# Running the tail of the expert-block loop under nested run-time conditions on the real block count

A Trainium2 kernel in Tile, reviewed for correctness before it was run.

## The reference

~~~python
import numpy as np
import jax
import jax.numpy as jnp
def _softmax(x, axis=-1):
    return jax.nn.softmax(x, axis=axis)
def _gelu(x):
    return jax.nn.gelu(x, approximate=True)
def _silu(x):
    return jax.nn.silu(x)
def _sigmoid(x):
    return jax.nn.sigmoid(x)
def _layernorm(x, axis=-1, eps=1e-05):
    m = jnp.mean(x, axis=axis, keepdims=True)
    v = jnp.var(x, axis=axis, keepdims=True)
    return (x - m) / jnp.sqrt(v + eps)
def _scatter_add(tgt, idx, src, axis=0):
    return tgt.at[idx].add(src)
def _segment_sum(src, seg, n):
    return jax.ops.segment_sum(src, seg, n)
kernel_name = 'mk_adaln_d1_jaxref_r4_f00bca'
def setup_inputs(seed: int=0):
    np.random.seed(seed)
    _w = jnp.asarray
    def _L0_attn_setup():
        import jax, jax.numpy as jnp
        import numpy as np
        EPS = 1e-08
        def _combine(c1, c2):
            a1, b1 = c1
            a2, b2 = c2
            return (a1 * a2, a2 * b1 + b2)
        key = jax.random.key(seed)
        ks = jax.random.split(key, 5)
        B, S, D = (4, 512, 256)
        H = 2 * D
        x = jax.random.normal(ks[0], (B, S, D), dtype=jnp.float32)
        rms_scale = jnp.ones((D,), dtype=jnp.float32)
        split_scale = jax.random.uniform(ks[1], (D,), dtype=jnp.float32)
        W_K = jax.random.normal(ks[2], (D, H), dtype=jnp.float32) * D ** (-0.5)
        W_ugg = jax.random.normal(ks[3], (D, 3 * H), dtype=jnp.float32) * D ** (-0.5)
        W_out = jax.random.normal(ks[4], (H, D), dtype=jnp.float32) * H ** (-0.5)
        return {'x': x, 'rms_scale': rms_scale, 'split_scale': split_scale, 'W_K': W_K, 'W_ugg': W_ugg, 'W_out': W_out}
    _L0_attn_in = _L0_attn_setup()
    def _L0_ffn_setup():
        import jax, jax.numpy as jnp
        import numpy as np
        N_EMBED = 256
        FFN_HIDDEN = 1024
        NUM_EXPERTS = 8
        TOP_K = 2
        key = jax.random.key(seed)
        ks = jax.random.split(key, 8)
        d, f, E = (N_EMBED, FFN_HIDDEN, NUM_EXPERTS)
        s_d = 1.0 / np.sqrt(d)
        s_f = 1.0 / np.sqrt(f)
        return {'x': jax.random.normal(ks[0], (2, 512, d), dtype=jnp.float32), 'Wg': jax.random.uniform(ks[1], (d, E), jnp.float32, -s_d, s_d), 'bg': jax.random.uniform(ks[2], (E,), jnp.float32, -s_d, s_d), 'W1': jax.random.uniform(ks[3], (E, d, f), jnp.float32, -s_d, s_d), 'b1': jax.random.uniform(ks[4], (E, f), jnp.float32, -s_d, s_d), 'W2': jax.random.uniform(ks[5], (E, f, d), jnp.float32, -s_f, s_f), 'b2': jax.random.uniform(ks[6], (E, d), jnp.float32, -s_f, s_f)}
    _L0_ffn_in = _L0_ffn_setup()
    _L0_c = _w((lambda *s: np.random.randn(*s).astype(np.float32) * 0.05)(4, 256))
    _L0_wmod = _w((lambda *s: np.random.randn(*s).astype(np.float32) * 0.05)(256, 6 * 256) * 256 ** (-0.5))
    _d = {'L0_attn_x': _L0_attn_in['x'], 'L0_attn_rms_scale': _L0_attn_in['rms_scale'], 'L0_attn_split_scale': _L0_attn_in['split_scale'], 'L0_attn_W_K': _L0_attn_in['W_K'], 'L0_attn_W_ugg': _L0_attn_in['W_ugg'], 'L0_attn_W_out': _L0_attn_in['W_out'], 'L0_ffn_Wg': _L0_ffn_in['Wg'], 'L0_ffn_bg': _L0_ffn_in['bg'], 'L0_ffn_W1': _L0_ffn_in['W1'], 'L0_ffn_b1': _L0_ffn_in['b1'], 'L0_ffn_W2': _L0_ffn_in['W2'], 'L0_ffn_b2': _L0_ffn_in['b2'], 'L0_c': _L0_c, 'L0_wmod': _L0_wmod}
    _x0 = _d['L0_attn_x']
    _d['L0_attn_x'] = jax.random.normal(jax.random.fold_in(jax.random.key(seed), 1), (4, 1024, 256), dtype=_x0.dtype)
    del _x0
    return _d
def reference(L0_attn_x, L0_attn_rms_scale, L0_attn_split_scale, L0_attn_W_K, L0_attn_W_ugg, L0_attn_W_out, L0_ffn_Wg, L0_ffn_bg, L0_ffn_W1, L0_ffn_b1, L0_ffn_W2, L0_ffn_b2, L0_c, L0_wmod):
    def _L0_attn_ref(x, rms_scale, split_scale, W_K, W_ugg, W_out):
        import jax, jax.numpy as jnp
        import numpy as np
        EPS = 1e-08
        def _combine(c1, c2):
            a1, b1 = c1
            a2, b2 = c2
            return (a1 * a2, a2 * b1 + b2)
        B, S, D = x.shape
        residual = x
        norm = jnp.linalg.norm(x, axis=-1, keepdims=True) * D ** (-0.5)
        xn = rms_scale * x / (norm + EPS) * split_scale
        K = jax.nn.sigmoid(xn @ W_K)
        u, g_in, g_out = jnp.split(xn @ W_ugg, 3, axis=-1)
        u = u * jax.nn.sigmoid(g_in) * (1.0 - K)
        g_out = jax.nn.sigmoid(g_out)
        Kshift = jnp.concatenate([jnp.zeros_like(K[:, :1]), K[:, :-1]], axis=1)
        _, outputs = jax.lax.associative_scan(_combine, (Kshift, u), axis=1)
        y = outputs * g_out @ W_out
        return y + residual
    def _L0_ffn_ref(x, Wg, bg, W1, b1, W2, b2):
        import jax, jax.numpy as jnp
        import numpy as np
        N_EMBED = 256
        FFN_HIDDEN = 1024
        NUM_EXPERTS = 8
        TOP_K = 2
        gate_scores = jax.nn.softmax(x @ Wg + bg, axis=-1)
        topk_scores, topk_idx = jax.lax.top_k(gate_scores, TOP_K)
        topk_scores = topk_scores / (jnp.sum(topk_scores, axis=-1, keepdims=True) + 1e-08)
        onehot = jax.nn.one_hot(topk_idx, NUM_EXPERTS, dtype=x.dtype)
        combine_w = jnp.einsum('bsk,bske->bse', topk_scores, onehot)
        output = jnp.zeros_like(x)
        for e in range(NUM_EXPERTS):
            h = jax.nn.gelu(x @ W1[e] + b1[e])
            y = h @ W2[e] + b2[e]
            output = output + y * combine_w[..., e:e + 1]
        return output
    x = L0_attn_x
    mod = (_silu(L0_c) @ L0_wmod).reshape(L0_c.shape[0], 6, 1, -1)
    sa, ca, ga, sb, cb, gb = (mod[:, 0], mod[:, 1], mod[:, 2], mod[:, 3], mod[:, 4], mod[:, 5])
    ga = (2 * (ga >= 0) - 1) * jnp.maximum(jnp.abs(ga), 0.25)
    gb = (2 * (gb >= 0) - 1) * jnp.maximum(jnp.abs(gb), 0.25)
    h = _layernorm(x, axis=-1) * (1 + ca) + sa
    x = x + ga * _L0_attn_ref(h, L0_attn_rms_scale, L0_attn_split_scale, L0_attn_W_K, L0_attn_W_ugg, L0_attn_W_out)
    h = _layernorm(x, axis=-1) * (1 + cb) + sb
    x = x + gb * _L0_ffn_ref(h, L0_ffn_Wg, L0_ffn_bg, L0_ffn_W1, L0_ffn_b1, L0_ffn_W2, L0_ffn_b2)
    return x
_drawn_inputs = setup_inputs
def setup_inputs(seed=0):
    import zlib
    import numpy as np
    out = dict(_drawn_inputs(seed))
    spreads = {'L0_attn_rms_scale': (1.0, 0.6)}
    factors = {'L0_attn_split_scale': 4.433,
     'L0_attn_W_K': 8.0,
     'L0_ffn_bg': 8.0,
     'L0_ffn_b1': 25.42,
     'L0_ffn_b2': 8.0}
    for name, (base, spread) in spreads.items():
        noise = np.random.default_rng([zlib.crc32(name.encode()), seed]).standard_normal(out[name].shape)
        drawn = base * np.exp(spread * noise) if base else spread * noise
        out[name] = jnp.asarray(drawn.astype(out[name].dtype))
    for name, factor in factors.items():
        out[name] = (out[name] * factor).astype(out[name].dtype)
    return out
~~~

## The kernel before

This version passed the check below.

~~~python
from contextlib import ExitStack
import concourse.bass as bass
import concourse.tile as tile
from concourse import mybir
from concourse.bass import IndirectOffsetOnAxis, ds, ts
from concourse.masks import make_identity
from concourse._compat import with_exitstack
F32 = mybir.dt.float32
I32 = mybir.dt.int32
AF = mybir.ActivationFunctionType
ALU = mybir.AluOpType
AX = mybir.AxisListType
PSUM = bass.MemoryType.PSUM
SP = mybir.EngineType.SP
@with_exitstack
def tile_adaln_block(
    ctx: ExitStack,
    tc: tile.TileContext,
    x: bass.AP,
    rms_scale: bass.AP,
    split_scale: bass.AP,
    W_K: bass.AP,
    W_ugg: bass.AP,
    W_out: bass.AP,
    Wg: bass.AP,
    bg: bass.AP,
    W1: bass.AP,
    b1: bass.AP,
    W2: bass.AP,
    b2: bass.AP,
    c: bass.AP,
    wmod: bass.AP,
    out: bass.AP,
):
    nc = tc.nc
    P = 128
    B, S, D = x.shape
    H = W_out.shape[0]
    E, _, F = W1.shape
    T = B * S
    KC = D // P
    HC = H // P
    FC = F // P
    NT = S // P
    TB = 512
    NB = S // TB
    NCH = T // TB
    TPB = TB // P
    TK = 256
    HK = TK // P
    LN_EPS = 1e-5
    RMS_EPS = 1e-8
    TOPK_EPS = 1e-8
    FAR = float(1 << 20)
    NJ = (2 * T + E * (TK - 1)) // TK
    BPE = T // TK
    NE = 8
    EARLY_B = 2
    assert NE <= (2 * EARLY_B * S - E * (TK - 1)) // TK
    dram = ctx.enter_context(tc.tile_pool(name="dram", bufs=1, space=bass.MemoryType.DRAM))
    hx = dram.tile([T, 2 * D], F32, tag="hx", name="hx")
    n_places = E * T + TK
    lists = dram.tile([n_places, 2], I32, tag="lists", name="lists")
    rows = dram.tile([B, 6, D], F32, tag="rows", name="rows")
    b1d = dram.tile([E, P, FC], F32, tag="b1d", name="b1d")
    out_rows = out.rearrange("b s d -> (b s) d")
    const = ctx.enter_context(tc.tile_pool(name="const", bufs=1))
    apool = ctx.enter_context(tc.tile_pool(name="attn", bufs=1))
    deep = ctx.enter_context(tc.tile_pool(name="deep", bufs=2))
    work = ctx.enter_context(tc.tile_pool(name="work", bufs=3))
    small = ctx.enter_context(tc.tile_pool(name="small", bufs=2))
    xpool = ctx.enter_context(tc.tile_pool(name="blocks", bufs=2))
    ps_tr = ctx.enter_context(tc.tile_pool(name="ps_tr", bufs=2, space=PSUM))
    ps_mm = ctx.enter_context(tc.tile_pool(name="ps_mm", bufs=4, space=PSUM))
    ps_y = ctx.enter_context(tc.tile_pool(name="ps_y", bufs=2, space=PSUM))
    order = ctx.enter_context(ExitStack())
    order.enter_context(
        tc.manual_schedule(
            engines={
                mybir.EngineType.PE, mybir.EngineType.DVE, mybir.EngineType.Pool,
                mybir.EngineType.Activation, mybir.EngineType.SP,
            }
        )
    )
    wk_sb = apool.tile([P, KC, H], F32, tag="wk", name="wk_sb")
    wu_sb = apool.tile([P, KC, 3 * H], F32, tag="wu", name="wu_sb")
    wo_sb = apool.tile([P, HC, D], F32, tag="wo", name="wo_sb")
    kts = [
        [apool.tile([P, TB + 1], F32, tag=f"kt{i}{hc}", name=f"kt{i}{hc}") for hc in range(HC)]
        for i in range(NB)
    ]
    ends = [apool.tile([P, TB], F32, tag=f"s{hc}", name=f"s{hc}") for hc in range(HC)]
    X = {}
    def load_x(c_: int, eng):
        xb = deep.tile([P, TPB, D], F32, tag="x", name=f"x_{c_}", bufs=5)
        b, i = divmod(c_, NB)
        src = x[b].rearrange("(n p) d -> p n d", p=P)
        eng.dma_start(out=xb, in_=src[:, ts(i, TPB), :])
        X[c_] = {"x": xb}
    setup_ctx = ctx.enter_context(ExitStack())
    setup = setup_ctx.enter_context(tc.tile_pool(name="setup", bufs=1))
    c_sb = setup.tile([B, D], F32, tag="c", name="c_sb")
    wmod_sb = setup.tile([P, KC, 6 * D], F32, tag="wmod", name="wmod_sb")
    b1_sb = setup.tile([E * FC, P], F32, tag="b1", name="b1_sb")
    rms_sb = setup.tile([P, KC], F32, tag="rms", name="rms_sb")
    split_sb = setup.tile([P, KC], F32, tag="split", name="split_sb")
    rs_sb = const.tile([P, KC], F32, tag="rs", name="rs_sb")
    wg_sb = const.tile([P, KC, E], F32, tag="wg", name="wg_sb")
    bg_sb = const.tile([P, E], F32, tag="bg", name="bg_sb")
    wmod_r = wmod.rearrange("(k p) m -> p k m", p=P)
    wu_r = W_ugg.rearrange("(k p) h -> p k h", p=P)
    nc.sync.dma_start(out=c_sb, in_=c)
    load_x(0, nc.scalar)
    nc.sync.dma_start(out=wmod_sb[:, :, : 2 * D], in_=wmod_r[:, :, : 2 * D])
    nc.sync.dma_start(out=wmod_sb[:, :, 2 * D :], in_=wmod_r[:, :, 2 * D :])
    nc.sync.dma_start(out=wk_sb, in_=W_K.rearrange("(k p) h -> p k h", p=P))
    for g in (1, 0, 2):
        nc.sync.dma_start(out=wu_sb[:, :, ts(g, H)], in_=wu_r[:, :, ts(g, H)])
    load_x(1, nc.sync)
    nc.sync.dma_start(out=wo_sb, in_=W_out.rearrange("(c p) d -> p c d", p=P))
    load_x(2, nc.sync)
    ident = const.tile([P, P], F32, tag="ident", name="ident")
    make_identity(nc, ident)
    ones = const.tile([P, P], F32, tag="ones", name="ones")
    nc.gpsimd.memset(ones, 1.0)
    before = const.tile([P, P], F32, tag="before", name="before")
    nc.gpsimd.affine_select(
        before, ones, [[1, P]], ALU.is_gt, 0.0, base=0, channel_multiplier=-1
    )
    rank_of = const.tile([P, NT, E], F32, tag="rank_of", name="rank_of")
    head = const.tile([P, E], F32, tag="head", name="head")
    for e in range(E):
        nc.gpsimd.memset(rank_of[:, :, e : e + 1], float(E - e))
        nc.gpsimd.memset(head[:, e : e + 1], float(e * T))
    again = const.tile([P, E, NT], F32, tag="again", name="again")
    nc.gpsimd.memset(again, 1.0)
    nc.gpsimd.memset(again[:, :, 0:1], 0.0)
    count = const.tile([P, E], F32, tag="count", name="count")
    nc.gpsimd.memset(count, 0.0)
    token = const.tile([P, NT], F32, tag="token", name="token")
    nc.gpsimd.iota(
        token, [[P, NT]], base=0, channel_multiplier=1, allow_small_or_imprecise_dtypes=True
    )
    number = const.tile([P, NJ], F32, tag="number", name="number")
    nc.gpsimd.iota(
        number, [[1, NJ]], base=0, channel_multiplier=0, allow_small_or_imprecise_dtypes=True
    )
    for hc in range(HC):
        nc.gpsimd.memset(kts[0][hc][:, 0:1], 0.0)
    n_pre = n_places // P
    pre = setup.tile([P, n_pre, 2], I32, tag="pre", name="pre")
    nc.gpsimd.memset(pre, 0)
    nc.gpsimd.iota(pre[:, :, 0], [[1, n_pre]], base=0, channel_multiplier=n_pre % P)
    expo = const.tile([P, 2, TPB], F32, tag="expo", name="expo")
    nc.gpsimd.memset(expo[:, 0, :], -0.5)
    nc.gpsimd.memset(expo[:, 1, :], 0.5)
    def clamp_gate(g, what: str):
        shape = [g.shape[0], D]
        size = setup.tile(shape, F32, tag="size", name=f"size{what}")
        sign = setup.tile(shape, F32, tag="sign", name=f"sign{what}")
        nc.vector.tensor_scalar(size, g, -1.0, 0.25, ALU.mult, ALU.max)
        nc.vector.tensor_max(size, size, g)
        nc.vector.tensor_scalar(sign, g, 0.0, 2.0, ALU.is_ge, ALU.mult)
        nc.vector.scalar_tensor_tensor(g, sign, -1.0, size, ALU.add, ALU.mult)
    def stats(xb, what: str):
        st = small.tile([P, TPB, 6], F32, tag="st", name=f"st_{what}")
        mv = small.tile([P, TPB, 2], F32, tag="mv", name=f"mv_{what}", bufs=4)
        rstd = small.tile([P, TPB], F32, tag="rstd", name=f"rstd_{what}", bufs=4)
        for n in range(TPB):
            nc.vector.bn_stats(st[:, n, :], xb[:, n, :])
        for n in range(TPB):
            nc.vector.bn_aggr(mv[:, n, :], st[:, n, :])
        nc.vector.tensor_scalar_add(rstd, mv[:, :, 1], LN_EPS)
        nc.gpsimd.tensor_tensor(rstd, rstd, expo[:, 0, :], ALU.pow)
        return mv, rstd
    def modulated(dst, xb, st, scale, shift, n):
        mv, rstd = st
        nc.vector.scalar_tensor_tensor(
            dst[:, n, :], xb[:, n, :], mv[:, n, 0:1], scale, ALU.subtract, ALU.mult
        )
        nc.vector.scalar_tensor_tensor(
            dst[:, n, :], dst[:, n, :], rstd[:, n : n + 1], shift, ALU.mult, ALU.add
        )
    sc = setup.tile([B, D], F32, tag="sc", name="sc")
    nc.scalar.activation(sc, c_sb, AF.Sigmoid)
    nc.vector.tensor_mul(sc, sc, c_sb)
    scT = setup.tile([P, KC, B], F32, tag="scT", name="scT")
    pt = ps_tr.tile([P, TB], F32, tag="tr", name="pt_c")
    for k in range(KC):
        nc.tensor.transpose(pt[:, k * B : (k + 1) * B], sc[:, ts(k, P)], ident[:B, :B])
    nc.vector.tensor_copy(scT.rearrange("p k b -> p (k b)"), pt[:, : KC * B])
    scB = setup.tile([P, KC, P], F32, tag="scB", name="scB")
    nc.vector.tensor_copy(scB, scT[:, :, 0:1].broadcast_to((P, KC, P)))
    mda = deep.tile([P, 2, D], F32, tag="mda", name="mda_0")
    mdf = deep.tile([P, 3, D], F32, tag="mdf", name="mdf_0")
    X[0]["stats"] = stats(X[0]["x"], "a0")
    def first_rows(i: int):
        w = min(TB, 5 * D - i * TB)
        pm = ps_mm.tile([P, TB], F32, tag="mm", name=f"pm0_{i}")
        for k in range(KC):
            nc.tensor.matmul(
                pm[:, :w],
                lhsT=scB[:, k, :],
                rhs=wmod_sb[:, k, ds(i * TB, w)],
                start=(k == 0),
                stop=(k == KC - 1),
            )
        return pm
    pm = first_rows(0)
    nc.vector.tensor_scalar_add(mda[:, 1, :], pm[:, D:], 1.0)
    nc.scalar.copy(mda[:, 0, :], pm[:, :D])
    pm = first_rows(1)
    nc.scalar.copy(mdf[:, 0:2, :].rearrange("p r d -> p (r d)"), pm)
    pm = first_rows(2)
    nc.scalar.activation(mdf[:, 2, :], pm[:, :D], AF.Identity, bias=ones[:, 0:1])
    rows_sb = setup.tile([B, 6, D], F32, tag="rows_sb", name="rows_sb")
    for i in range(6 * D // TB):
        pm = ps_mm.tile([P, TB], F32, tag="mm", name=f"pm_{i}")
        for k in range(KC):
            nc.tensor.matmul(
                pm[:B, :],
                lhsT=scT[:, k, :],
                rhs=wmod_sb[:, k, ts(i, TB)],
                start=(k == 0),
                stop=(k == KC - 1),
            )
        nc.scalar.copy(rows_sb[:, 2 * i : 2 * i + 2, :].rearrange("b r d -> b (r d)"), pm[:B, :])
    with nc.allow_non_contiguous_dma(reason="a few hundred elements, once"):
        nc.scalar.dma_start(out=rms_sb, in_=rms_scale.rearrange("(k p) -> p k", p=P))
        nc.scalar.dma_start(out=split_sb, in_=split_scale.rearrange("(k p) -> p k", p=P))
    def other_loads():
        nc.scalar.dma_start(out=b1_sb, in_=b1.rearrange("e (c p) -> (e c) p", p=P))
        nc.scalar.dma_start(out=wg_sb, in_=Wg.rearrange("(k p) e -> p k e", p=P))
        nc.scalar.dma_start(out=bg_sb, in_=bg.rearrange("(o e) -> o e", o=1).broadcast_to((P, E)))
    def other_rows():
        for j in (1, 4):
            nc.vector.tensor_scalar_add(rows_sb[:, j, :], rows_sb[:, j, :], 1.0)
        for j in (2, 5):
            clamp_gate(rows_sb[:, j, :], f"r{j}")
        nc.sync.dma_start(out=rows, in_=rows_sb)
        nc.vector.tensor_single_scalar(pre[:, :, 0], pre[:, :, 0], P - 1, ALU.bitwise_and)
        b1T = setup.tile([P, E, FC], F32, tag="b1T", name="b1T")
        pb = ps_tr.tile([P, TB], F32, tag="tr", name="pt_b1")
        nc.tensor.transpose(pb[:, : E * FC], b1_sb, ident[: E * FC, : E * FC])
        nc.vector.tensor_copy(b1T.rearrange("p e c -> p (e c)"), pb[:, : E * FC])
        nc.scalar.dma_start(out=lists.rearrange("(p r) c -> p r c", p=P), in_=pre)
        with nc.allow_non_contiguous_dma(reason="rows of 32 bytes, once"):
            nc.scalar.dma_start(out=b1d.rearrange("e p c -> p e c"), in_=b1T)
    MDA, MDF = {0: mda}, {0: mdf}
    def load_mda(b: int):
        if b < B:
            MDA[b] = deep.tile([P, 2, D], F32, tag="mda", name=f"mda_{b}")
            nc.sync.dma_start(out=MDA[b], in_=rows[b : b + 1, :2, :].broadcast_to((P, 2, D)))
    def load_mdf(b: int):
        if b < B:
            MDF[b] = deep.tile([P, 3, D], F32, tag="mdf", name=f"mdf_{b}")
            nc.sync.dma_start(out=MDF[b], in_=rows[b : b + 1, 2:5, :].broadcast_to((P, 3, D)))
    hx_stores, hx_gates, x1_stores = [], [], []
    def store_gb(b: int):
        hx_gates.append(
            nc.scalar.dma_start(
                out=hx[ts(b, S), D:], in_=rows[b, 5:6, :].broadcast_to((S, D))
            )
        )
    def wide_row(row):
        return row.unsqueeze(1).broadcast_to((P, TPB, D))
    WO = {}
    def scale_out(b: int):
        WO[b] = deep.tile([P, HC, D], F32, tag="wob", name=f"wo_{b}", bufs=1)
        nc.vector.tensor_mul(
            WO[b], wo_sb, MDF[b][:, 0, :].unsqueeze(1).broadcast_to((P, HC, D))
        )
    def a_stats(c_):
        X[c_]["stats"] = stats(X[c_]["x"], f"a{c_}")
    def a_mod(c_):
        h = deep.tile([P, TPB, D], F32, tag="h", name=f"h_{c_}")
        u = work.tile([P, TPB, D], F32, tag="u", name=f"u_{c_}", bufs=1)
        X[c_].update(h=h, u=u)
        md = MDA[c_ // NB]
        for n in range(TPB):
            modulated(h, X[c_]["x"], X[c_]["stats"], md[:, 1, :], md[:, 0, :], n)
    def a_square(c_):
        h, u = X[c_]["h"], X[c_]["u"]
        ss = small.tile([P, TPB], F32, tag="ss", name=f"ss_{c_}")
        X[c_]["ss"] = ss
        for n in range(TPB):
            nc.scalar.activation(
                u[:, n, :], h[:, n, :], AF.Square, accum_out=ss[:, n : n + 1]
            )
    def a_root(c_):
        ss = X[c_]["ss"]
        nc.vector.tensor_scalar(ss, ss, 1.0 / D, 1e-30, ALU.mult, ALU.max)
        nc.gpsimd.tensor_tensor(ss, ss, expo[:, 1, :], ALU.pow)
    def a_scale(c_):
        h, ss, u = X[c_]["h"], X[c_]["ss"], X[c_]["u"]
        nc.vector.tensor_scalar_add(ss, ss, RMS_EPS)
        nc.vector.reciprocal(ss, ss)
        for n in range(TPB):
            nc.vector.tensor_scalar_mul(u[:, n, :], h[:, n, :], ss[:, n : n + 1])
    def a_skip(c_):
        h, xb = X[c_]["h"], X[c_]["x"]
        nc.gpsimd.tensor_mul(h, h, wide_row(MDF[c_ // NB][:, 0, :]))
        nc.gpsimd.tensor_add(xb, xb, h)
    def transposes(src, dst, what, scales):
        for k in range(KC):
            pt = ps_tr.tile([P, TB], F32, tag="tr", name=f"pt{what}_{k}")
            for t in range(TPB):
                nc.tensor.transpose(pt[:, ts(t, P)], src[:, t, ts(k, P)], ident)
            if scales:
                nc.scalar.activation(dst[:, k, :], pt, AF.Copy, scale=rs_sb[:, k : k + 1])
            else:
                nc.scalar.copy(dst[:, k, :], pt)
    def a_turn(c_):
        hT = deep.tile([P, KC, TB], F32, tag="hT", name=f"hT_{c_}")
        X[c_]["hT"] = hT
        transposes(X[c_]["u"], hT, f"a{c_}", True)
    def project(c_, hc, mid=()):
        hT = X[c_]["hT"]
        part = c_ % NB
        X[c_].setdefault("z", [])
        z = work.tile([P, TB], F32, tag="z", name=f"z_{c_}_{hc}", bufs=6)
        X[c_]["z"].append(z)
        kt = kts[part][hc]
        nu = work.tile([P, TB], F32, tag="nu", name=f"nu_{c_}_{hc}", bufs=2)
        go = work.tile([P, TB], F32, tag="go", name=f"go_{c_}_{hc}", bufs=2)
        def product(w, col, what):
            ps = ps_mm.tile([P, TB], F32, tag="mm", name=f"p{what}_{c_}_{hc}")
            for k in range(KC):
                nc.tensor.matmul(
                    ps,
                    lhsT=w[:, k, col : col + P],
                    rhs=hT[:, k, :],
                    start=(k == 0),
                    stop=(k == KC - 1),
                )
            return ps
        ps = product(wk_sb, hc * P, "k")
        nc.scalar.activation(kt[:, 1:], ps, AF.Sigmoid)
        if part < NB - 1:
            nc.scalar.activation(kts[part + 1][hc][:, 0:1], ps[:, TB - 1 :], AF.Sigmoid)
        nc.scalar.activation(nu, product(wu_sb, H + hc * P, "gi"), AF.Sigmoid)
        for step in mid:
            step()
        nc.vector.tensor_mul(nu, nu, product(wu_sb, hc * P, "u"))
        nc.scalar.activation(go, product(wu_sb, 2 * H + hc * P, "go"), AF.Sigmoid)
        nc.vector.scalar_tensor_tensor(nu, kt[:, 1:], 1.0, nu, ALU.subtract, ALU.mult)
        if part < NB - 1:
            s_ = ends[hc]
        else:
            s_ = work.tile([P, TB], F32, tag="s", name=f"s_{c_}_{hc}", bufs=2)
        first = 0.0 if part == 0 else ends[hc][:, TB - 1 :]
        nc.vector.tensor_tensor_scan(s_, kt[:, :TB], nu, first, ALU.mult, ALU.subtract)
        nc.vector.tensor_mul(z, s_, go)
    def o_pe(c_):
        z, wo = X[c_]["z"], WO[c_ // NB]
        X[c_]["py"] = []
        for q in range(TPB // 2):
            py = ps_y.tile([P, 2, D], F32, tag="y", name=f"pya_{c_}_{q}")
            X[c_]["py"].append(py)
            for t in range(2):
                for hc in range(HC):
                    nc.tensor.matmul(
                        py[:, t, :],
                        lhsT=z[hc][:, ts(2 * q + t, P)],
                        rhs=wo[:, hc, :],
                        start=(hc == 0),
                        stop=(hc == HC - 1),
                    )
    def o_resid(c_):
        xb = X[c_]["x"]
        b, i = divmod(c_, NB)
        for q in range(TPB // 2):
            at = ds(2 * q, 2)
            nc.vector.tensor_add(xb[:, at, :], xb[:, at, :], X[c_]["py"][q])
        x1_stores.append(
            nc.sync.dma_start(
                out=out[b].rearrange("(n p) d -> p n d", p=P)[:, ts(i, TPB), :], in_=xb
            )
        )
    def f_stats(c_):
        X[c_]["stats"] = stats(X[c_]["x"], f"f{c_}")
    def f_shift(c_):
        mv, rstd = X[c_]["stats"]
        nmr = small.tile([P, TPB], F32, tag="nmr", name=f"nmr_{c_}")
        X[c_]["nmr"] = nmr
        nc.vector.scalar_tensor_tensor(nmr, mv[:, :, 0], -1.0, rstd, ALU.mult, ALU.mult)
    def f_norm(c_):
        h, xb, nmr, (_, rstd) = new_h2(c_), X[c_]["x"], X[c_]["nmr"], X[c_]["stats"]
        for n in range(TPB):
            nc.scalar.activation(
                h[:, n, :], xb[:, n, :], AF.Identity,
                bias=nmr[:, n : n + 1], scale=rstd[:, n : n + 1],
            )
    def new_h2(c_):
        X[c_]["h2"] = deep.tile([P, TPB, D], F32, tag="h2", name=f"h2_{c_}")
        return X[c_]["h2"]
    def f_mod(c_):
        h, md = X[c_]["h2"], MDF[c_ // NB]
        nc.vector.tensor_mul(h, h, wide_row(md[:, 2, :]))
        nc.gpsimd.tensor_add(h, h, wide_row(md[:, 1, :]))
    def f_mod_alone(c_):
        h, md = new_h2(c_), MDF[c_ // NB]
        for n in range(TPB):
            modulated(h, X[c_]["x"], X[c_]["stats"], md[:, 2, :], md[:, 1, :], n)
    def f_store(c_):
        b, i = divmod(c_, NB)
        hx_stores.append(
            nc.sync.dma_start(
                out=hx[ts(b, S), :D].rearrange("(n p) d -> p n d", p=P)[:, ts(i, TPB), :],
                in_=X[c_]["h2"],
            )
        )
    def f_turn(c_):
        hT = deep.tile([P, KC, TB], F32, tag="hT2", name=f"hT2_{c_}", bufs=1)
        X[c_]["hT2"] = hT
        transposes(X[c_]["h2"], hT, f"f{c_}", False)
    sh = [P, NT, E]
    def wide(v):
        return v.unsqueeze(2).broadcast_to((P, NT, E))
    def over(v):
        return v.unsqueeze(1).broadcast_to((P, NT, E))
    R = {}
    def f_gate(c_):
        b, i = divmod(c_, NB)
        if i == 0:
            R[b] = {"p": small.tile(sh, F32, tag="p", name=f"p_{b}")}
        hT = X[c_]["hT2"]
        pl = ps_tr.tile([P, TPB, E], F32, tag="tr", name=f"pl_{c_}")
        for n in range(TPB):
            for k in range(KC):
                nc.tensor.matmul(
                    pl[:, n, :],
                    lhsT=hT[:, k, ts(n, P)],
                    rhs=wg_sb[:, k, :],
                    start=(k == 0),
                    stop=(k == KC - 1),
                )
        nc.vector.tensor_add(
            R[b]["p"][:, ts(i, TPB), :], pl, bg_sb.unsqueeze(1).broadcast_to((P, TPB, E))
        )
    scattered = {"out": [], "in": []}
    waiting = []
    between = const.tile([P, 1], F32, tag="between", name="between")
    def scatter(place, what, kind):
        waiting.append((place, what, kind))
    def drain(n: int):
        for _ in range(min(n, len(waiting))):
            nc.gpsimd.memset(between, 0.0)
            scatter_now(*waiting.pop(0))
    def scatter_now(place, what, kind):
        ins = nc.gpsimd.indirect_dma_start(
            out=lists[:, :],
            out_offset=IndirectOffsetOnAxis(ap=place, axis=0),
            in_=what,
            in_offset=None,
            bounds_check=E * T - 1,
            oob_is_err=False,
        )
        for other in scattered[kind]:
            tc.declare_no_dep(ins.ins, other.ins, reason="other places")
        if kind == "in" and not scattered[kind]:
            wait_for(ins, scattered["out"])
        scattered[kind].append(ins)
    def r_softmax(b):
        p = R[b]["p"]
        m = small.tile([P, NT], F32, tag="m", name=f"m_{b}")
        nc.vector.tensor_reduce(m, p, AX.X, ALU.max)
        nc.vector.tensor_sub(p, p, wide(m))
    def r_exp(b):
        nc.scalar.activation(R[b]["p"], R[b]["p"], AF.Exp)
    def r_pick(b):
        p = R[b]["p"]
        m = small.tile([P, NT], F32, tag="m", name=f"m2_{b}")
        nc.vector.tensor_reduce(m, p, AX.X, ALU.add)
        nc.vector.reciprocal(m, m)
        nc.vector.tensor_mul(p, p, wide(m))
        pick = [small.tile(sh, F32, tag=f"pick{r}", name=f"pick{r}_{b}") for r in range(2)]
        best = [small.tile([P, NT], F32, tag=f"best{r}", name=f"best{r}_{b}") for r in range(2)]
        rest = small.tile(sh, F32, tag="rest", name=f"rest_{b}")
        key = small.tile(sh, F32, tag="key", name=f"key_{b}")
        top = small.tile([P, NT], F32, tag="top", name=f"top_{b}")
        for r in range(2):
            src = p if r == 0 else rest
            nc.vector.tensor_reduce(best[r], src, AX.X, ALU.max)
            nc.vector.tensor_tensor(key, src, wide(best[r]), ALU.is_equal)
            nc.vector.tensor_mul(key, key, rank_of)
            nc.vector.tensor_reduce(top, key, AX.X, ALU.max)
            nc.vector.tensor_tensor(pick[r], key, wide(top), ALU.is_equal)
            if r == 0:
                nc.vector.scalar_tensor_tensor(rest, pick[0], -2.0, p, ALU.mult, ALU.add)
        R[b].update(pick=pick, best=best, key=key)
        chose = small.tile(sh, F32, tag="chose", name=f"chose_{b}")
        nc.vector.tensor_add(chose, pick[0], pick[1])
        upto = small.tile([P, E, NT], F32, tag="upto", name=f"upto_{b}")
        by_e = small.tile([P, E, NT], F32, tag="by_e", name=f"by_e_{b}")
        nc.vector.tensor_copy(by_e, chose.rearrange("p n e -> p e n"))
        nc.vector.tensor_tensor_scan(
            upto.rearrange("p e n -> p (e n)"),
            again.rearrange("p e n -> p (e n)"),
            by_e.rearrange("p e n -> p (e n)"),
            0.0,
            ALU.mult,
            ALU.add,
        )
        earlier = small.tile(sh, F32, tag="earlier", name=f"earlier_{b}")
        nc.vector.tensor_sub(earlier, upto.rearrange("p e n -> p n e"), chose)
        ended = small.tile([P, E], F32, tag="ended", name=f"ended_{b}")
        nc.vector.tensor_copy(ended, upto[:, :, NT - 1])
        R[b].update(chose=chose, earlier=earlier, ended=ended)
        total = small.tile([P, NT], F32, tag="total", name=f"total_{b}")
        nc.vector.tensor_add(total, best[0], best[1])
        nc.vector.tensor_scalar_add(total, total, TOPK_EPS)
        nc.vector.reciprocal(total, total)
        pay = [small.tile([P, NT, 2], I32, tag=f"pay{r}", name=f"pay{r}_{b}") for r in range(2)]
        for r in range(2):
            nc.vector.tensor_scalar_add(pay[r][:, :, 0], token, float(b * S))
            nc.vector.tensor_mul(pay[r][:, :, 1].bitcast(F32), best[r], total)
        R[b]["pay"] = pay
    def r_rank_pe(b):
        chose = R[b]["chose"]
        pr = ps_tr.tile([P, NT + 1, E], F32, tag="tr", name=f"pr_{b}")
        flat = pr[:, :NT, :].rearrange("p n e -> p (n e)")
        nc.tensor.matmul(
            flat, lhsT=before, rhs=chose.rearrange("p n e -> p (n e)"), start=True, stop=False
        )
        nc.tensor.matmul(
            flat, lhsT=ones, rhs=R[b]["earlier"].rearrange("p n e -> p (n e)"),
            start=False, stop=True,
        )
        nc.tensor.matmul(pr[:, NT, :], lhsT=ones, rhs=R[b]["ended"], start=True, stop=True)
        R[b]["pr"] = pr
    def r_place(b):
        pick, pay, key, pr = (R[b][n] for n in ("pick", "pay", "key", "pr"))
        rank = small.tile(sh, F32, tag="rank", name=f"rank_{b}")
        nc.vector.tensor_add(rank, pr[:, :NT, :], over(count))
        nc.vector.tensor_add(count, count, pr[:, NT, :])
        if b == 0:
            nm = 2
            shn = [P, nm, E]
            gap = small.tile(shn, F32, tag="gap", name="gap", bufs=1)
            at = small.tile(shn, F32, tag="at", name="at", bufs=1)
            no = small.tile(shn, F32, tag="no", name="no", bufs=1)
            ati = small.tile(shn, I32, tag="ati", name="ati", bufs=1)
            payn = small.tile([P, nm, 2], I32, tag="payn", name="payn", bufs=1)
            nc.gpsimd.memset(payn, 0)
            nc.vector.tensor_copy(payn[:, :, 0], token[:, :nm])
            nc.vector.tensor_sub(
                gap, token[:, :nm].unsqueeze(2).broadcast_to(tuple(shn)), rank[:, :nm, :]
            )
            nc.vector.scalar_tensor_tensor(
                at, gap, -1.0, head.unsqueeze(1).broadcast_to(tuple(shn)), ALU.mult, ALU.add
            )
            nc.vector.tensor_scalar(no, gap, float(P), FAR, ALU.is_ge, ALU.mult)
            nc.vector.tensor_add(at, at, no)
            nc.vector.scalar_tensor_tensor(
                at, R[b]["chose"][:, :nm, :], FAR, at, ALU.mult, ALU.add
            )
            nc.vector.tensor_scalar_add(ati, at, float(P - 1))
            for n in range(nm):
                for e in range(E):
                    scatter(ati[:, n, e : e + 1], payn[:, n, :], "out")
        nc.vector.tensor_add(rank, rank, over(head))
        for r in range(2):
            place = small.tile([P, NT], F32, tag=f"place{r}", name=f"place{r}_{b}")
            placei = small.tile([P, NT], I32, tag=f"placei{r}", name=f"placei{r}_{b}")
            nc.vector.tensor_mul(key, pick[r], rank)
            nc.vector.tensor_reduce(place, key, AX.X, ALU.add)
            nc.vector.tensor_copy(placei, place)
            for n in range(NT):
                scatter(placei[:, n : n + 1], pay[r][:, n, :], "in")
    def blocks_of(shift: float):
        what = f"{int(shift)}"
        nbi = small.tile([P, E], I32, tag=f"nbi{what}", name=f"nbi{what}", bufs=1)
        nb = small.tile([P, E], F32, tag=f"nb{what}", name=f"nb{what}", bufs=1)
        nc.vector.tensor_scalar_add(nbi, count, shift)
        nc.vector.tensor_single_scalar(nbi, nbi, TK.bit_length() - 1, ALU.arith_shift_right)
        nc.vector.tensor_copy(nb, nbi)
        return nb
    def up_to(nb, what):
        cum = small.tile([P, E], F32, tag=f"cum{what}", name=f"cum{what}", bufs=1)
        nc.vector.tensor_tensor_scan(cum, ones[:, :E], nb, 0.0, ALU.mult, ALU.add)
        return cum
    def table(cum, step, lead, n, what):
        tab = small.tile([P, 2, n], I32, tag=f"tab{what}", name=f"tab{what}", bufs=1)
        past = small.tile([P, n, E], F32, tag="past", name=f"past{what}", bufs=1)
        who = small.tile([P, n], F32, tag="who", name=f"who{what}", bufs=1)
        at = small.tile([P, n], F32, tag="atb", name=f"atb{what}", bufs=1)
        shape = (P, n, E)
        nc.vector.tensor_tensor(
            past,
            number[:, :n].unsqueeze(2).broadcast_to(shape),
            cum.unsqueeze(1).broadcast_to(shape),
            ALU.is_ge,
        )
        nc.vector.tensor_reduce(who, past, AX.X, ALU.add)
        nc.vector.tensor_mul(past, past, step.unsqueeze(1).broadcast_to(shape))
        nc.vector.tensor_reduce(at, past, AX.X, ALU.add)
        nc.vector.tensor_scalar_min(tab[:, 0, :], who, float(E - 1))
        nc.vector.tensor_sub(at, number[:, :n], at)
        if lead is not None:
            nc.vector.tensor_scalar(at, at, lead, None, ALU.add)
        nc.vector.scalar_tensor_tensor(at, who, float(BPE), at, ALU.mult, ALU.add)
        nc.vector.tensor_scalar_min(tab[:, 1, :], at, float(E * BPE))
        return tab
    done = const.tile([P, E + 1], F32, tag="done", name="done")
    nc.gpsimd.memset(done, 0.0)
    def early_table():
        nb = blocks_of(0.0)
        cum = up_to(nb, "e")
        tab = table(cum, nb, None, NE, "e")
        left = small.tile([P, E], F32, tag="left", name="left", bufs=1)
        nc.vector.tensor_sub(left, nb, cum)
        nc.vector.tensor_scalar(left, left, float(NE), 0.0, ALU.add, ALU.max)
        nc.vector.tensor_tensor(done[:, :E], left, nb, ALU.min)
        return tab
    def late_table():
        nb = blocks_of(float(TK - 1))
        nc.vector.tensor_sub(nb, nb, done[:, :E])
        cum = up_to(nb, "l")
        step = small.tile([P, E], F32, tag="step", name="step", bufs=1)
        nc.vector.tensor_sub(step, done[:, :E], done[:, 1:])
        nc.vector.tensor_add(step, step, nb)
        return table(cum, step, done[:, 0:1], NJ - NE, "l")
    by_block = lists.rearrange("(j h p) c -> j p h c", p=P, h=HK)
    W1r = W1.rearrange("e (k p) f -> e p k f", p=P)
    W2r = W2.rearrange("e (c p) d -> e p c d", p=P)
    why = "both are clamped on the chip"
    BK = {}
    pools = {}
    def seen(j: int):
        return EARLY_B * S if j < NE else T
    def fetch(j: int, tab, i: int):
        wpool = pools["w"]
        e = nc.values_load(
            tab[0:1, 0, i : i + 1], engines=[SP], min_val=0, max_val=E - 1,
            skip_runtime_bounds_check_because=why,
        )
        at = nc.values_load(
            tab[0:1, 1, i : i + 1], engines=[SP], min_val=0, max_val=E * BPE,
            skip_runtime_bounds_check_because=why,
        )
        ent = xpool.tile([P, HK, 2], I32, tag="ent", name=f"ent_{j}", bufs=4)
        with nc.allow_non_contiguous_dma(reason="pairs of a list"):
            ld = nc.sync.dma_start(out=ent, in_=by_block[at])
        hb, gathers = [], []
        for t in range(HK):
            g = xpool.tile([P, 2 * D], F32, tag=f"hb{t}", name=f"hb_{j}_{t}", bufs=3)
            gathers.append(
                nc.gpsimd.indirect_dma_start(
                    out=g, out_offset=None, in_=hx[: seen(j), :],
                    in_offset=IndirectOffsetOnAxis(ap=ent[:, t, 0:1], axis=0),
                    bounds_check=seen(j) - 1, oob_is_err=False,
                )
            )
            hb.append(g)
        w1 = wpool.tile([P, KC, F], F32, tag="w1", name=f"w1_{j}")
        w2 = wpool.tile([P, FC, D], F32, tag="w2", name=f"w2_{j}")
        bb = wpool.tile([P, FC], F32, tag="bb", name=f"bb_{j}")
        b2b = wpool.tile([P, D], F32, tag="b2b", name=f"b2b_{j}")
        nc.sync.dma_start(out=w1, in_=W1r[e])
        nc.sync.dma_start(out=bb, in_=b1d[e])
        nc.sync.dma_start(out=w2, in_=W2r[e])
        nc.sync.dma_start(out=b2b, in_=b2[ds(e, 1), :].broadcast_to((P, D)))
        BK[j] = dict(ent=ent, hb=hb, w1=w1, w2=w2, bb=bb, b2b=b2b, ld=ld, gathers=gathers, acc=[])
    def wait_for(ins, others):
        for other in others:
            tc.add_manual_dep(
                ins.ins, other.ins.name,
                mybir.DependencyInfo(mybir.DependencyClass.Sync, mybir.DependencyReason.DATA),
                reason="all of it is there",
            )
    def b_turn(j: int):
        hb = BK[j]["hb"]
        pt = ps_tr.tile([P, KC, TK], F32, tag="tr", name=f"ptx_{j}")
        for k in range(KC):
            for t in range(HK):
                nc.tensor.transpose(pt[:, k, ts(t, P)], hb[t][:, ts(k, P)], ident)
        xT = xpool.tile([P, KC, TK], F32, tag="xT", name=f"xT_{j}")
        nc.vector.tensor_copy(xT, pt)
        BK[j]["xT"] = xT
    def b_up(j: int):
        w1, bb, xT = (BK[j][n] for n in ("w1", "bb", "xT"))
        g = xpool.tile([P, FC, TK], F32, tag="g", name=f"g_{j}", bufs=1)
        BK[j]["g"] = g
        for f2 in range(FC // 2):
            ph = ps_mm.tile([P, 2, TK], F32, tag="mm", name=f"ph_{j}_{f2}")
            for u in range(2):
                fc = 2 * f2 + u
                for k in range(KC):
                    nc.tensor.matmul(
                        ph[:, u, :],
                        lhsT=w1[:, k, ts(fc, P)],
                        rhs=xT[:, k, :],
                        start=(k == 0),
                        stop=(k == KC - 1),
                    )
            for u in range(2):
                fc = 2 * f2 + u
                nc.scalar.activation(
                    g[:, fc, :], ph[:, u, :], AF.Gelu_apprx_tanh, bias=bb[:, fc : fc + 1]
                )
    def b_down(j: int):
        g, w2, b2b, ent, hb = (BK[j][n] for n in ("g", "w2", "b2b", "ent", "hb"))
        for t in range(HK):
            py = ps_y.tile([P, D], F32, tag="y", name=f"pye_{j}_{t}")
            for fc in range(FC):
                nc.tensor.matmul(
                    py,
                    lhsT=g[:, fc, ts(t, P)],
                    rhs=w2[:, fc, :],
                    start=(fc == 0),
                    stop=(fc == FC - 1),
                )
            yb = xpool.tile([P, D], F32, tag="yb", name=f"yb_{j}_{t}", bufs=4)
            nc.vector.tensor_add(yb, py, b2b)
            nc.vector.scalar_tensor_tensor(
                yb, yb, ent[:, t, 1:2].bitcast(F32), hb[t][:, D:], ALU.mult, ALU.mult
            )
            BK[j]["acc"].append(
                nc.gpsimd.indirect_dma_start(
                    out=out_rows[: seen(j)],
                    out_offset=IndirectOffsetOnAxis(ap=ent[:, t, 0:1], axis=0),
                    in_=yb, in_offset=None, bounds_check=seen(j) - 1, oob_is_err=True,
                    compute_op=ALU.add,
                )
            )
    a_mod(0)
    a_square(0)
    a_root(0)
    a_stats(1)
    nc.vector.tensor_mul(rs_sb, rms_sb, split_sb)
    a_scale(0)
    a_turn(0)
    clamp_gate(mdf[:, 0, :], "0")
    tab = {}
    for c_ in range(NCH):
        nxt, prv, old = c_ + 1, c_ - 1, c_ - 2
        more, was, been = nxt < NCH, prv >= 0, old >= 0
        b, part = divmod(c_, NB)
        route = old // NB if been and old % NB == NB - 1 else None
        placed = (c_ - 3) // NB if c_ >= 3 and (c_ - 3) % NB == NB - 1 else None
        if c_ + 3 < NCH:
            load_x(c_ + 3, nc.sync)
        if more:
            a_mod(nxt)
        if placed is not None:
            r_place(placed)
        project(c_, 0, [lambda: a_square(nxt)] if more else [])
        drain(4)
        a_skip(c_)
        if was:
            o_pe(prv)
            o_resid(prv)
        if been:
            f_turn(old)
        if part == NB - 1:
            load_mdf(b + 1)
        if c_ == 0:
            other_loads()
            other_rows()
        if part == 0:
            scale_out(b)
        if more:
            a_root(nxt)
        if was:
            f_stats(prv)
        if placed == EARLY_B - 1:
            tab["e"] = early_table()
        project(c_, 1)
        drain(4)
        if been:
            f_gate(old)
        if part == 0:
            if c_ == 0:
                setup_ctx.close()
                pools["w"] = ctx.enter_context(tc.tile_pool(name="weights", bufs=2))
            load_mda(b + 1)
            if c_ == 0:
                load_mdf(1)
        if more:
            a_scale(nxt)
        else:
            fetch(0, tab["e"], 0)
            wait_for(BK[0]["ld"], scattered["out"] + scattered["in"])
            fetch(1, tab["e"], 1)
        if was:
            f_shift(prv)
        if route is not None:
            r_softmax(route)
        project(
            c_, 2,
            ([lambda: f_norm(prv)] if was else [])
            + ([lambda: r_exp(route)] if route is not None else []),
        )
        drain(4)
        if more:
            a_turn(nxt)
        else:
            b_turn(0)
        if part == 0:
            store_gb(b)
        if c_ + 2 < NCH:
            a_stats(c_ + 2)
        if was:
            f_mod(prv)
            f_store(prv)
        if route is not None:
            r_pick(route)
        project(c_, 3)
        drain(4)
        if route is not None:
            r_rank_pe(route)
    last = NCH - 1
    fetch(2, tab["e"], 2)
    f_turn(last - 1)
    r_place(B - 2)
    b_up(0)
    b_turn(1)
    o_pe(last)
    f_gate(last - 1)
    o_resid(last)
    f_stats(last)
    drain(4)
    b_down(0)
    fetch(3, tab["e"], 3)
    f_mod_alone(last)
    f_store(last)
    drain(6)
    b_up(1)
    f_turn(last)
    b_turn(2)
    b_down(1)
    fetch(4, tab["e"], 4)
    drain(6)
    f_gate(last)
    r_softmax(B - 1)
    b_up(2)
    r_exp(B - 1)
    b_turn(3)
    r_pick(B - 1)
    r_rank_pe(B - 1)
    b_down(2)
    fetch(5, tab["e"], 5)
    r_place(B - 1)
    def later(j: int):
        if j < NE:
            fetch(j, tab["e"], j)
        elif j < NJ:
            fetch(j, tab["l"], j - NE)
    for j in range(3, NJ):
        b_up(j)
        if j == 3:
            tab["l"] = late_table()
        if j + 1 < NJ:
            b_turn(j + 1)
        drain(8)
        b_down(j)
        if j == NE:
            for ins in BK[j]["acc"]:
                wait_for(ins, x1_stores)
        later(j + 3)
        if j + 3 == NE:
            wait_for(BK[NE]["ld"], scattered["in"])
            for ins in BK[NE]["gathers"]:
                wait_for(ins, hx_stores + hx_gates)
    order.close()
_INS = [
    "L0_attn_x", "L0_attn_rms_scale", "L0_attn_split_scale", "L0_attn_W_K", "L0_attn_W_ugg",
    "L0_attn_W_out", "L0_ffn_Wg", "L0_ffn_bg", "L0_ffn_W1", "L0_ffn_b1", "L0_ffn_W2", "L0_ffn_b2",
    "L0_c", "L0_wmod",
]
_OUTS = [((4, 1024, 256), "float32")]
def kernel(**inputs):
    import numpy as _np
    import concourse.bacc as _bacc
    import concourse.tile as _tile
    from concourse import mybir as _mybir
    from concourse.bass_utils import run_bass_kernel_spmd as _run
    nc = _bacc.Bacc("TRN2", target_bir_lowering=False, num_devices=1)
    arrays, args = {}, []
    for name in _INS:
        a = _np.ascontiguousarray(inputs[name])
        arrays[f"in_{name}_dram"] = a
        args.append(nc.dram_tensor(f"in_{name}_dram", a.shape, _mybir.dt.from_np(a.dtype), kind="ExternalInput").ap())
    for i, (shape, dtype) in enumerate(_OUTS):
        dt = _mybir.dt.from_np(_np.dtype(dtype))
        args.append(nc.dram_tensor(f"out_{i}_dram", shape, dt, kind="ExternalOutput").ap())
    with _tile.TileContext(nc) as tc:
        tile_adaln_block(tc, *args)
    r = _run(nc, [arrays], core_ids=[0])
    got = tuple(r.results[0][f"out_{i}_dram"] for i in range(len(_OUTS)))
    return got[0]
~~~

## The change

The expert phase reserves NJ = 39 blocks of 256 list entries, the worst case over all routings, but a given routing fills only the sum of the per-expert rounded-up counts, at least 32. The change has `late_table` also return that sum. It runs blocks 3 to 31 unconditionally and puts the remaining seven in nested `tc.If(n_blocks > j)` bodies, so empty blocks cost no `b_up` or `b_down` matmuls and no accumulating stores. The three-block prefetch and the one-block-ahead transposes keep the order they had.

~~~diff
--- before.py
+++ after.py
@@ -619,9 +619,11 @@
         cum = up_to(nb, "l")
         step = small.tile([P, E], F32, tag="step", name="step", bufs=1)
         nc.vector.tensor_sub(step, done[:, :E], done[:, 1:])
         nc.vector.tensor_add(step, step, nb)
-        return table(cum, step, done[:, 0:1], NJ - NE, "l")
+        total = small.tile([P, 1], I32, tag="totalb", name="totalb", bufs=1)
+        nc.vector.tensor_scalar_add(total, cum[:, E - 1 :], float(NE))
+        return table(cum, step, done[:, 0:1], NJ - NE, "l"), total
     by_block = lists.rearrange("(j h p) c -> j p h c", p=P, h=HK)
     W1r = W1.rearrange("e (k p) f -> e p k f", p=P)
     W2r = W2.rearrange("e (c p) d -> e p c d", p=P)
     why = "both are clamped on the chip"
@@ -846,24 +848,37 @@
         if j < NE:
             fetch(j, tab["e"], j)
         elif j < NJ:
             fetch(j, tab["l"], j - NE)
-    for j in range(3, NJ):
+    def block(j: int):
         b_up(j)
-        if j == 3:
-            tab["l"] = late_table()
         if j + 1 < NJ:
             b_turn(j + 1)
-        drain(8)
+        if waiting:
+            drain(8)
         b_down(j)
+        later(j + 3)
+    sure = 2 * T // TK
+    for j in range(3, sure):
+        if j == 3:
+            tab["l"], total = late_table()
+        block(j)
         if j == NE:
             for ins in BK[j]["acc"]:
                 wait_for(ins, x1_stores)
-        later(j + 3)
         if j + 3 == NE:
             wait_for(BK[NE]["ld"], scattered["in"])
             for ins in BK[NE]["gathers"]:
                 wait_for(ins, hx_stores + hx_gates)
+    n_blocks = nc.values_load(
+        total[0:1, 0:1], min_val=sure, max_val=NJ, skip_runtime_bounds_check_because=why
+    )
+    def rest(j: int):
+        with tc.If(n_blocks > j):
+            block(j)
+            if j + 1 < NJ:
+                rest(j + 1)
+    rest(sure)
     order.close()
 _INS = [
     "L0_attn_x", "L0_attn_rms_scale", "L0_attn_split_scale", "L0_attn_W_K", "L0_attn_W_ugg",
     "L0_attn_W_out", "L0_ffn_Wg", "L0_ffn_bg", "L0_ffn_W1", "L0_ffn_b1", "L0_ffn_W2", "L0_ffn_b2",
~~~

## The check

The check is the build for the chip, then a run in the instruction-level simulator with its race detector on. The run must end, and the outputs must be finite and agree with the reference within bounds. The ways it can end:

A. it passes
B. a data race: two accesses to the same memory (SBUF, PSUM or DRAM) that nothing orders, a PSUM bank conflict among them
C. a semaphore race: a wait that different increments can meet, or an increment or clear that is not ordered with a wait and can change what the wait sees
D. deadlock or hang: instructions wait on each other for ever, whether the build finds the cycle, the simulator stops, or the run times out
E. NaN or inf turns up in an output or on the way
F. wrong values: finite, but they differ from the reference by more than the check allows
G. a read of memory that was never written or still holds another tile's data, or an access out of bounds
H. the build refuses the kernel: no space, an operand or instruction that the hardware rules do not allow, or a check of the builder such as low-precision accumulation
I. the chip stops the program with an error

## The review, before the run

**Block count.** T = 4096 and TK = 256, so `sure = 2 * T // TK` = 32 and NJ = 10232 // 256 = 39. The early table always hands out exactly NE = 8 full blocks, because (4096 - 2040) // 256 = 8. `done` therefore sums to 8, and `cum[:, E - 1 :]` plus 8 is the sum of ceil(count/256), between 32 and 39. The fp32 values are small integers, so the I32 write is exact. `min_val=sure, max_val=NJ` holds.

**Indices.** Block 31 transposes block 32 and fetches block 34 unconditionally. Body j uses tiles fetched by block j-3 and transposed by block j-1, and nesting makes both run whenever body j runs. A fetched block that goes unused reads prefilled list places and clamped indices, as before.

**Moved code.** `late_table()` now precedes `b_up(3)`, but `r_place(B - 1)` still comes earlier, so `count` is final. `wait_for(... x1_stores)` moves past `later(j + 3)` but still names the accumulate instructions of block 8. The list and hx waits still attach to `BK[NE]` at j = 5. At most a few dozen scatters are queued and drain well before block 32, so none falls inside a condition.

**Space.** The added `totalb` tile is one small slot. A rough sum of all pools gives about 207.4 KiB against the 208 KiB the Trainium skill's "SBUF — State Buffer" page gives as usable. That is tight, but an extra 32 bytes fits. No PSUM tag or depth changes.

**Slots that cross the new boundary.**
- `ent` has 4 slots. ent_34 replaces ent_30, which is finished. Safe for this replacement.
- `hb0` and `hb1` have 3 slots. hb_34 replaces hb_31, last read in `b_down(31)`, before the fetch. hb_35 replaces hb_32, released in the same body. Safe.
- `xT` has 2 slots. xT_33 replaces xT_31. Safe. `g` has one slot, whose use in block j ends at `b_down(j)`. Safe.
- `w1`, `w2`, `bb` and `b2b` have 2 slots, from `tc.tile_pool(name="weights", bufs=2)`, while the fetch distance is 3. This is the doubtful place.

When block 31 ends with `later(j + 3)`, w1_32 and w1_33 hold both slots. The write `nc.sync.dma_start(out=w1, in_=W1r[e])` of fetch(34) needs the slot of w1_32. That slot is released only after `b_up(32)`, which comes later in the code.

In the straight-line loop this was harmless. SP stalled at the DMA, PE went on to the next `b_up`, and the slot came free. The old code relied on the same thing at `fetch(2, tab["e"], 2)`, placed before `b_up(0)`.

Now `b_up(32)` sits inside `with tc.If(n_blocks > j):`. A conditional is scheduled as one unit and cannot interleave with instructions outside it. SP's order is fixed by `tc.manual_schedule`, and the body holds SP work (fetch(35)), so the unit must follow fetch(34) on SP. Fetch(34) in turn waits for a read inside the unit.

Data dependence closes the same cycle without the manual order. The nested bodies read hb_34 and w1_34, so the outer conditional needs fetch(34) finished before it starts.

The pattern repeats one level down. Fetch(35) in body 32 needs the slot of w1_33, whose last reader `b_up(33)` is inside the next nested condition. The w2 slots behave the same way through `b_down`.

The least trustworthy place is the hand-over from block 31 to `rest(sure)` with two weight slots and a distance of three. The scheduler should find no slot to give w1_34 and report a deadlock at build. Smaller doubts are a builder rule about conditions under a manual schedule, and the thin SBUF margin.

Chances: A 0.10, B 0.01, C 0.02, D 0.78, E 0.01, F 0.02, G 0.02, H 0.03, I 0.01.

Forecast: D.

## The result

The version deadlocked.

~~~text
DeadlockException: Deadlock detected!
Tile w1_34_5564 (needed by I-5568, InstDMACopy from kernel.py::662) is waiting for a slot of tag 'w1' of pool 'weights' (bufs=2); all of that tag's slots are held by w1_32_5384, w1_33_5474.
If the tiles on a line above must be live at the same time, raise bufs= for their tag or give some of them another tag.
  line 903, in kernel: with _tile.TileContext(nc) as tc:
~~~

## The repair

A later version passed the same check. Against the failing version:

~~~diff
--- before.py
+++ after.py
@@ -627,26 +627,32 @@
     W1r = W1.rearrange("e (k p) f -> e p k f", p=P)
     W2r = W2.rearrange("e (c p) d -> e p c d", p=P)
     why = "both are clamped on the chip"
-    BK = {}
+    BK, tab = {}, {}
     pools = {}
+    kept = {}
+    def turns(pool, n: int, shape, dtype, tag: str, j: int):
+        slots = kept.setdefault(tag, [None] * n)
+        if slots[j % n] is None:
+            slots[j % n] = pool.tile(shape, dtype, tag=f"{tag}{j % n}", name=f"{tag}_{j % n}", bufs=1)
+        return slots[j % n]
     def seen(j: int):
         return EARLY_B * S if j < NE else T
-    def fetch(j: int, tab, i: int):
-        wpool = pools["w"]
-        e = nc.values_load(
-            tab[0:1, 0, i : i + 1], engines=[SP], min_val=0, max_val=E - 1,
+    def entry(j: int, row: int, most: int):
+        what, i = (tab["e"], j) if j < NE else (tab["l"], j - NE)
+        return nc.values_load(
+            what[0:1, row, i : i + 1], engines=[SP], min_val=0, max_val=most,
             skip_runtime_bounds_check_because=why,
         )
-        at = nc.values_load(
-            tab[0:1, 1, i : i + 1], engines=[SP], min_val=0, max_val=E * BPE,
-            skip_runtime_bounds_check_because=why,
-        )
-        ent = xpool.tile([P, HK, 2], I32, tag="ent", name=f"ent_{j}", bufs=4)
+    def fetch_rows(j: int):
+        if j >= NJ:
+            return
+        at = entry(j, 1, E * BPE)
+        ent = turns(xpool, 4, [P, HK, 2], I32, "ent", j)
         with nc.allow_non_contiguous_dma(reason="pairs of a list"):
             ld = nc.sync.dma_start(out=ent, in_=by_block[at])
         hb, gathers = [], []
         for t in range(HK):
-            g = xpool.tile([P, 2 * D], F32, tag=f"hb{t}", name=f"hb_{j}_{t}", bufs=3)
+            g = turns(xpool, 3, [P, 2 * D], F32, f"hb{t}", j)
             gathers.append(
                 nc.gpsimd.indirect_dma_start(
                     out=g, out_offset=None, in_=hx[: seen(j), :],
@@ -655,15 +661,24 @@
                 )
             )
             hb.append(g)
-        w1 = wpool.tile([P, KC, F], F32, tag="w1", name=f"w1_{j}")
-        w2 = wpool.tile([P, FC, D], F32, tag="w2", name=f"w2_{j}")
-        bb = wpool.tile([P, FC], F32, tag="bb", name=f"bb_{j}")
-        b2b = wpool.tile([P, D], F32, tag="b2b", name=f"b2b_{j}")
+        BK[j] = dict(ent=ent, hb=hb, ld=ld, gathers=gathers, acc=[])
+    def fetch_weights(j: int):
+        if j >= NJ:
+            return
+        wpool = pools["w"]
+        e = entry(j, 0, E - 1)
+        w1 = turns(wpool, 2, [P, KC, F], F32, "w1", j)
+        w2 = turns(wpool, 2, [P, FC, D], F32, "w2", j)
+        bb = turns(wpool, 2, [P, FC], F32, "bb", j)
+        b2b = turns(wpool, 2, [P, D], F32, "b2b", j)
         nc.sync.dma_start(out=w1, in_=W1r[e])
         nc.sync.dma_start(out=bb, in_=b1d[e])
         nc.sync.dma_start(out=w2, in_=W2r[e])
         nc.sync.dma_start(out=b2b, in_=b2[ds(e, 1), :].broadcast_to((P, D)))
-        BK[j] = dict(ent=ent, hb=hb, w1=w1, w2=w2, bb=bb, b2b=b2b, ld=ld, gathers=gathers, acc=[])
+        BK[j].update(w1=w1, w2=w2, bb=bb, b2b=b2b)
+    def fetch(j: int):
+        fetch_rows(j + 3)
+        fetch_weights(j + 2)
     def wait_for(ins, others):
         for other in others:
             tc.add_manual_dep(
@@ -677,7 +692,7 @@
         for k in range(KC):
             for t in range(HK):
                 nc.tensor.transpose(pt[:, k, ts(t, P)], hb[t][:, ts(k, P)], ident)
-        xT = xpool.tile([P, KC, TK], F32, tag="xT", name=f"xT_{j}")
+        xT = turns(xpool, 2, [P, KC, TK], F32, "xT", j)
         nc.vector.tensor_copy(xT, pt)
         BK[j]["xT"] = xT
     def b_up(j: int):
@@ -734,7 +749,6 @@
     a_scale(0)
     a_turn(0)
     clamp_gate(mdf[:, 0, :], "0")
-    tab = {}
     for c_ in range(NCH):
         nxt, prv, old = c_ + 1, c_ - 1, c_ - 2
         more, was, been = nxt < NCH, prv >= 0, old >= 0
@@ -782,9 +796,11 @@
         if more:
             a_scale(nxt)
         else:
-            fetch(0, tab["e"], 0)
+            fetch_rows(0)
+            fetch_weights(0)
             wait_for(BK[0]["ld"], scattered["out"] + scattered["in"])
-            fetch(1, tab["e"], 1)
+            fetch_rows(1)
+            fetch_weights(1)
         if was:
             f_shift(prv)
         if route is not None:
@@ -813,7 +829,7 @@
         if route is not None:
             r_rank_pe(route)
     last = NCH - 1
-    fetch(2, tab["e"], 2)
+    fetch_rows(2)
     f_turn(last - 1)
     r_place(B - 2)
     b_up(0)
@@ -824,7 +840,7 @@
     f_stats(last)
     drain(4)
     b_down(0)
-    fetch(3, tab["e"], 3)
+    fetch(0)
     f_mod_alone(last)
     f_store(last)
     drain(6)
@@ -832,7 +848,7 @@
     f_turn(last)
     b_turn(2)
     b_down(1)
-    fetch(4, tab["e"], 4)
+    fetch(1)
     drain(6)
     f_gate(last)
     r_softmax(B - 1)
@@ -842,13 +858,8 @@
     r_pick(B - 1)
     r_rank_pe(B - 1)
     b_down(2)
-    fetch(5, tab["e"], 5)
+    fetch(2)
     r_place(B - 1)
-    def later(j: int):
-        if j < NE:
-            fetch(j, tab["e"], j)
-        elif j < NJ:
-            fetch(j, tab["l"], j - NE)
     def block(j: int):
         b_up(j)
         if j + 1 < NJ:
@@ -856,7 +867,7 @@
         if waiting:
             drain(8)
         b_down(j)
-        later(j + 3)
+        fetch(j)
     sure = 2 * T // TK
     for j in range(3, sure):
         if j == 3:
~~~

## Which parts matter

Each of these was run through the same check:

- the repair without its part at lines 680 to 737 (from `xT = xpool.tile([P, KC, TK], F32, tag="xT", name=f"xT_{j}")`) of the failing version: deadlocked ("DeadlockException: Deadlock detected! / Tile xT_34_5464 (needed by I-5429, BassTileConditionalBlock from kernel.py::888) is waiting for a slot of tag 'xT' of pool 'blocks' (bufs=2); all of that tag's slots are held by xT_32_5289, xT_33_5380. / If the tiles on a line above must be live at the same time, raise bufs= for their tag or give some of them another tag.")

## Why

**The fault.** `sure = 2 * T // TK` is 32, so block 31 is the last unconditional trip and block 32 is the first under `with tc.If(n_blocks > j):`. Each block ends with `later(j + 3)`, and the weight tags live in a pool with `bufs=2`.

In code order, `later(34)` runs at the end of block 31, outside any condition. Fetches 32 and 33 were issued at the ends of blocks 29 and 30, so w1_32 and w1_33 hold both slots. The write `nc.sync.dma_start(out=w1, in_=W1r[e])` of fetch 34 is the waiter. It counts out to line 662, the line the message names. The slot it needs is w1_32's, whose last reader is `b_up(32)`. That reader stands later in the code, as the first call inside the outermost conditional.

The straight-line loop also had its waiter before its releaser: fetch j+3 waited for `b_up(j + 1)`. It passed because SP could stall there while PE went on. A conditional is scheduled as one unit, so `b_up(32)` cannot be pulled out of it. The unit also contains SP work and, deeper in the nest, readers of w1_34, so it comes after the fetch. The fetch waits for a last read inside the unit, and the unit waits for the fetch. Earlier fetches escape this: w1_33, for example, waits for `b_up(31)`, which is unconditional.

**The repair, two linked changes.**

- `fetch` now calls `fetch_weights(j + 2)` instead of reaching three blocks ahead. The weights written after block j replace those of block j, whose readers `b_up(j)` and `b_down(j)` already stand earlier in the code. Nothing waits on a later conditional.
- `turns` replaces rotating slots by fixed tiles (`bufs=1`, one tag per position) for `ent`, `hb`, the weights and `xT`. Reuse becomes an ordinary write-after-read on one tile, with no slot release across a conditional's boundary.

The run of parts shows the second change is needed for `xT`. The part at 680 to 737 holds two edits: the `xT` line, and the removal of a later `tab = {}`, which only rebinds an empty dictionary before its first use. With that part left out, xT_34 finds its tag held by xT_32 and xT_33, and the waiter is a `BassTileConditionalBlock`. Here the code order is the other way round. xT_32 is made by `b_turn(32)` in block 31, outside, and read by `b_up(32)`, inside the outer conditional. xT_34 is made by `b_turn(34)` in block 33, later and deeper. So an earlier last read is not enough when the holder was made outside the conditional. The waiter's number, I-5429, lies between xT_33_5380 and xT_34_5464, which suggests the conditional of block 33, after `b_up(32)` in code order. The likely reason is then that the release of xT_32 counts only once the outer unit ends; no message states this.

Tiles left rotating in the passing version (`g`, `yb` and the PSUM tiles of the bodies) are made and last read in the same block body. That fits the rule.

This is a cure. With two fixed tiles a distance of at most two is required for correct data, since a fetch 34 placed before `b_up(32)` would overwrite block 32's weights. Little prefetch should be lost, because two slots already held w1_34 back until `b_up(32)`.

`entry`, the moved `tab` and the removal of `later` are plumbing.

**Not settled.** Shortening the distance alone with rotating weight slots was not run; by the xT result it would probably still fail. Raising `bufs` to 3 for the weights was not run. Whether `hb` and `ent` would have failed as rotating tags was not run.

## On a chip

The build stops with `DeadlockException`, so no program reaches a chip. The Trainium skill's "Debugging Trainium Hangs" page lists an unsatisfiable set of semaphore waits as a cause of hangs, but nothing shown tells whether this order, if emitted, would hang on silicon.

## The review in hindsight

The review chose D, named the waiter and both holders that the tool later reported, and placed the fault at the hand-over to the conditionals. The deciding step was to ask of each prefetch distance whether the slot's last reader had moved into the conditional: "That slot is released only after `b_up(32)`, which comes later in the code." It then explained why the same lookahead had been harmless in straight-line code.

It has a real flaw. It closed `xT` with "xT_33 replaces xT_31. Safe." and stopped at the first replacement. The next one, xT_34 for xT_32, reuses a tile made in block 31 and read inside the first conditional, and the repair without the `xT` edit deadlocked exactly there.

The line "hb_35 replaces hb_32, released in the same body" rests on an unchecked assumption, that a tile made outside a conditional gives up its slot part-way through it. No run tested `hb`. Following each tag past block 31 until it replaced a holder read inside a conditional, and noting where that holder was made, would have raised the doubt.

## What to carry to other kernels

When a loop tail moves under a run-time condition, list every rotating tag and, for each replacement near the boundary, place the holder's creation, its last reader and the new tile's first write inside or outside the condition. A prefetch that runs further ahead than its slot count may pass in straight-line code because another engine's last read frees the slot later; it deadlocks once that read sits inside a unit that must follow the prefetch. A holder made outside and last read inside can also block a new tile deeper in the nest, even though the read comes earlier in the code. Fixed tiles reused in turn avoid these slot waits, but each overwrite must then stand after the last read of the old contents.
